# A change to a kernel

A Trainium2 kernel in raw Bass for eight cores. Each change is traced through the code before it is run; then its result is given, and at the end why.

## The inputs

From the reference program:

~~~python
kernel_name = 'mk_macaron_d1_jaxref_1024_4acb8f'
def setup_inputs(seed: int = 0):
    np.random.seed(seed)
    _w = jnp.asarray
    def _L0_attn_setup():
        import jax, jax.numpy as jnp
        import numpy as np
        N_HEADS = 16
        key = jax.random.key(seed)
        k1, k2 = jax.random.split(key)
        B, N, D = (2, 2048, 1024)
        hidden_states = jax.random.normal(k1, (B, N, D), dtype=jnp.float32)
        std = 0.02 / np.sqrt(2.0 * 24 * D)
        queries_weight = jax.random.normal(k2, (D, D), dtype=jnp.float32) * std
        return {'hidden_states': hidden_states, 'queries_weight': queries_weight}
    _L0_attn_in = _L0_attn_setup()
    def _L0_ffn_setup():
        import jax, jax.numpy as jnp
        import numpy as np
        B, N, D = (4, 2048, 1024)
        SPARSITY = 0.01
        key = jax.random.key(seed)
        k1, k2, k3 = jax.random.split(key, 3)
        x = jax.random.normal(k1, (B, N, D), dtype=jnp.float32)
        spatial = jax.random.normal(k2, (D, D), dtype=jnp.float32) * 0.02
        freq = jnp.fft.fft(spatial, axis=-1)
        k = int(D * SPARSITY)
        mag = jnp.abs(freq)
        kth = jax.lax.top_k(mag, k)[0][:, -1:]
        w_sparse = jnp.where(mag >= kth, freq, 0.0 + 0j)
        bias = jax.random.normal(k3, (D,), dtype=jnp.float32) * 0.01
        return {'x': x, 'w_freq_real': jnp.real(w_sparse).astype(jnp.float32), 'w_freq_imag': jnp.imag(w_sparse).astype(jnp.float32), 'bias': bias}
    _L0_ffn_in = _L0_ffn_setup()
    _d = {
        "L0_attn_hidden_states": _L0_attn_in["hidden_states"],
        "L0_attn_queries_weight": _L0_attn_in["queries_weight"],
        "L0_ffn_w_freq_real": _L0_ffn_in["w_freq_real"],
        "L0_ffn_w_freq_imag": _L0_ffn_in["w_freq_imag"],
        "L0_ffn_bias": _L0_ffn_in["bias"],
    }
    _x0 = _d["L0_attn_hidden_states"]
    _d["L0_attn_hidden_states"] = jax.random.normal(jax.random.fold_in(jax.random.key(seed), 1), (8, 4096, 1024), dtype=_x0.dtype)
    del _x0
    return _d
~~~

## The kernel

This version passes the check below. Parts that the changes do not touch are left out, as marked.

~~~python
import contextlib
import numpy as np
import concourse.bass as bass
import concourse.mybir as mybir
from concourse.bass_utils import run_bass_kernel_spmd
F32 = mybir.dt.float32
F16 = mybir.dt.float16
F32R = mybir.dt.float32r
BF16 = mybir.dt.bfloat16
AF = mybir.ActivationFunctionType
ALU = mybir.AluOpType
AX = mybir.AxisListType
D = 1024
T = 4096
NG = T // 128
NP = NG // 2
NH = 16
EPS = 1e-5
# ... lines 19 to 24 stand in the diff
for _P in range(NP):
    if _P:
        RING.append((3, 2 * _P - 1))
    if _P < NP - 1:
        RING += [(1, 2 * _P + 2), (1, 2 * _P + 3)]
    RING.append((3, 2 * _P))
RING.append((3, NG - 1))
RPOS = {item: i for i, item in enumerate(RING)}
def build_program():
    nc = bass.Bass("TRN2", target_bir_lowering=False)
    d_x = nc.dram_tensor("x", [T, D], F32, kind="ExternalInput")
    d_wq = nc.dram_tensor("wq", [D, D], F32, kind="ExternalInput")
    d_wra = nc.dram_tensor("wra", [512, D], F32, kind="ExternalInput")
    d_wrb = nc.dram_tensor("wrb", [512, D], F32, kind="ExternalInput")
    d_wia = nc.dram_tensor("wia", [512, D], F32, kind="ExternalInput")
    d_wib = nc.dram_tensor("wib", [512, D], F32, kind="ExternalInput")
    d_bias = nc.dram_tensor("bias", [D], F32, kind="ExternalInput")
    d_tab = nc.dram_tensor("tab", [D, 512], F32, kind="ExternalInput")
    d_mask = nc.dram_tensor("mask128", [128, 128], F32, kind="ExternalInput")
    d_id = nc.dram_tensor("ident", [128, 128], F32, kind="ExternalInput")
    d_out = nc.dram_tensor("out", [T, D], F32, kind="ExternalOutput")
    with contextlib.ExitStack() as S0:
        E0 = S0.enter_context
        with contextlib.ExitStack() as S2:
            ps_all = S2.enter_context(nc.psum_tensor("ps_all", [128, 4096], F32))
        ps_T = E0(nc.psum_tensor("ps_T", [128, 1024], F32))
        ps_A = [E0(nc.psum_tensor("ps_A0", [128, 1024], F32)),
                E0(nc.psum_tensor("ps_A1", [128, 1024], F32))]
        ps_S = E0(nc.psum_tensor("ps_S", [128, 512], F32))
        def sem(name):
            return E0(nc.semaphore(name))
# ... lines 56 to 74 left out
        m_mf = sem("m_mf")
# ... lines 76 to 87 left out
        m_sz = sem("m_sz")
        m_dx = [sem("m_dx%d" % i) for i in range(NSLOT)]
        m_do = [sem("m_do%d" % i) for i in range(NSLOT)]
        m_bn = {k: sem("m_bn%d" % k) for k in (1, 2, 3)}
        m_mv = {k: sem("m_mv%d" % k) for k in (1, 2, 3)}
        m_ve = {k: sem("m_ve%d" % k) for k in (1, 2, 3)}
        m_rs = {k: sem("m_rs%d" % k) for k in (1, 2, 3)}
        m_n = {k: sem("m_n%d" % k) for k in (1, 2, 3)}
        m_b = {k: sem("m_b%d" % k) for k in (1, 3)}
# ... lines 97 to 112 stand in the diff
        gq = E0(nc.sbuf_tensor("gq", [128, 16], F32))
        sexp = E0(nc.sbuf_tensor("sexp", [128, 2], F32))
        snv = E0(nc.sbuf_tensor("snv", [128, 2], F32))
# ... lines 116 to 122 stand in the diff
        with contextlib.ExitStack() as S1:
            E1 = S1.enter_context
            tst = E1(nc.sbuf_tensor("tst", [128, 4096], F32))
# ... lines 126 to 128 left out
            tV = E1(nc.sbuf_tensor("tV", [128, 4096], F32R))
            gX = E1(nc.sbuf_tensor("gX", [128, 8192], F32R))
            gY = E1(nc.sbuf_tensor("gY", [128, 8192], F32R))
            uX = [E1(nc.sbuf_tensor("uX0", [128, 4096], F32R))]
            uY = [E1(nc.sbuf_tensor("uY0", [128, 4096], F32R))]
# ... lines 134 to 138 left out
            uY.append(E1(nc.sbuf_tensor("uY1", [128, 4096], F32R)))
            vc = E1(nc.sbuf_tensor("vc", [128, 1024], F32))
            vt = E1(nc.sbuf_tensor("vt", [128, 2048], F32))
        nA = [E0(nc.sbuf_tensor("nA%d" % j, [128, 1024], F32)) for j in range(2)]
        R = [E0(nc.sbuf_tensor("R%d" % j, [128, 1024], F32)) for j in range(2)]
        with contextlib.ExitStack() as S1:
            wqA = S1.enter_context(nc.sbuf_tensor("wqA", [128, 4096], F32))
        R += [E0(nc.sbuf_tensor("R%d" % j, [128, 1024], F32)) for j in range(2, NSLOT)]
        with contextlib.ExitStack() as S1:
# ... lines 148 to 164 stand in the diff
        wQY = E0(nc.sbuf_tensor("wQY", [128, 8192], F16))
        pU = [E0(nc.sbuf_tensor("pU%d" % j, [128, 1024], F16)) for j in range(2)]
        E0(nc.sbuf_tensor("pad3", [128, 1024], F32))
        pV = [E0(nc.sbuf_tensor("pV%d" % j, [128, 1024], F16)) for j in range(2)]
        sbias = E0(nc.sbuf_tensor("sbias", [128, 1024], F32))
        pU.append(E0(nc.sbuf_tensor("pU2", [128, 1024], F16)))
        pV.append(E0(nc.sbuf_tensor("pV2", [128, 1024], F16)))
        block = E0(nc.Block())
        def tile128(buf, ob, j):
            return buf[:, 1024 * ob + 128 * j:1024 * ob + 128 * (j + 1)]
# ... lines 175 to 178 left out
        def sc_(m, i):
            return scal[:, 6 * m + i:6 * m + i + 1]
        def sy_load(sy, g):
            sy.dma_start(R[g % NSLOT][:, :], d_x[128 * g:128 * (g + 1), :]
                         ).then_inc(m_dx[g % NSLOT], 16)
        @block.sync
        def _(sy):
# ... lines 186 to 221 left out
            for g in range(NG):
                sy.wait_ge(m_e[3], g + 1)
                sy.dma_start(d_out[128 * g:128 * (g + 1), :], R[g % NSLOT][:, :]
                             ).then_inc(m_do[g % NSLOT], 16)
                if g + NSLOT < NG:
                    sy.wait_ge(m_do[g % NSLOT], 16 * (g // NSLOT + 1))
                    sy_load(sy, g + NSLOT)
            for s in range(NSLOT):
                sy.wait_ge(m_do[s], 16 * len(range(s, NG, NSLOT)))
            sy.wait_ge(m_dsm, 32)
            sy.wait_ge(m_dbias, 16)
        def gp_scales(gp, m, undo):
            gp.wait_ge(m_nv, m + 1)
            gp.tensor_scalar(sc_(m, 5), snv[:, m:m + 1], TINY, None,
                             op0=ALU.add).then_inc(m_sc[m], 1)
            gp.wait_ge(m_sc[m], 1)
            gp.tensor_tensor(sc_(m, 0), sc_(m, 5), sexp[:, 0:1], op=ALU.pow).then_inc(m_sc[m], 1)
            gp.tensor_tensor(sc_(m, 1), sc_(m, 5), sexp[:, 1:2], op=ALU.pow).then_inc(m_sc[m], 1)
            gp.wait_ge(m_sc[m], 3)
            gp.tensor_scalar(sc_(m, 2), sc_(m, 0), WS * (SPH - 1.0), None,
                             op0=ALU.mult).then_inc(m_sc[m], 1)
            gp.tensor_scalar(sc_(m, 3), sc_(m, 0), WS * SPH, None,
                             op0=ALU.mult).then_inc(m_sc[m], 1)
            gp.tensor_scalar(sc_(m, 4), sc_(m, 1), undo / WS, None,
                             op0=ALU.mult).then_inc(m_sc[m], 1)
        def gp_rstd(gp, k, g):
            gp.wait_ge(m_mv[k], g + 1)
# ... lines 249 to 256 stand in the diff
            r = R[g % NSLOT]
            gp.wait_ge(m_n[k], g + 1)
            gp.tensor_tensor(r[:, :], r[:, :], sbias[:, :], op=ALU.add).then_inc(m_b[k], 1)
        @block.gpsimd
        def _(gp):
            gp.memset(s_ones[:, :], 1.0).then_inc(m_ones, 1)
            gp.memset(sexp[:, 0:1], -0.5).then_inc(m_exp, 1)
            gp.memset(sexp[:, 1:2], 0.5).then_inc(m_exp, 1)
            gp.wait_ge(m_exp, 2)
# ... lines 266 to 272 stand in the diff
            gp.wait_ge(m_bh, 1)
            gp_bias(gp, 1, 0)
# ... lines 275 to 281 stand in the diff
                    gp_bias(gp, 3, 2 * P - 1)
                if P < NP:
                    gp_rstd(gp, 2, 2 * P)
                    gp_rstd(gp, 2, 2 * P + 1)
                if P < NP - 1:
# ... lines 287 to 290 left out
                if P < NP:
                    gp_rstd(gp, 3, 2 * P)
                    gp_bias(gp, 3, 2 * P)
        def pe_transpose(pe, k, g, src):
            pe.wait_ge(m_n[k], g + 1)
            for i in range(8):
                last = pe.matmul(ps_T[:, 128 * i:128 * (i + 1)], src[:, 128 * i:128 * (i + 1)],
                                 sid[:, :], is_transpose=True,
                                 start=(i % 4 == 0), stop=(i % 4 == 3))
            last.then_inc(m_t[k], 1)
# ... lines 301 to 308 stand in the diff
            for kb in range(8):
                for h in range(2):
                    pe.matmul(ps_A[a][:, 512 * h:512 * (h + 1)], u[:, 128 * kb:128 * (kb + 1)],
                              wMX[:, 1024 * kb + 512 * h:1024 * kb + 512 * (h + 1)],
                              start=(kb == 0), stop=False)
            pe.wait_ge(m_pv[k], g + 1)
            for kb in range(8):
                for h in range(2):
                    last = pe.matmul(ps_A[a][:, 512 * h:512 * (h + 1)],
                                     v[:, 128 * kb:128 * (kb + 1)],
# ... lines 319 to 385 stand in the diff
                pe.wait_ge(m_tu, y + 1)
                pe.wait_ge(m_tv, y + 1)
                pe.wait_ge(m_gx, 4 * y + 4)
                pe.wait_ge(m_gy, 4 * y + 4)
                for b in range(8):
# ... lines 391 to 393 left out
                    for r in range(4 * y, 4 * y + 4):
                        pe.matmul(bank(b), tile128(gX, r, b), tU[:, 512 * r:512 * (r + 1)],
                                  start=(r == 4 * y), stop=False)
                        last = pe.matmul(bank(b), tile128(gY, r, b),
                                         tV[:, 512 * r:512 * (r + 1)],
                                         start=False, stop=(r == 4 * y + 3))
                    last.then_inc(m_u, 1)
# ... lines 401 to 406 left out
            for at in range(4):
# ... lines 408 to 411 left out
                for n, (x, y) in enumerate(((0, 0), (1, 0), (0, 1), (1, 1))):
                    b = bank(4 * (at % 2) + n)
                    for r in range(4 * y, 4 * y + 4):
# ... lines 415 to 417 left out
                        last = pe.matmul(b, uY[x][:, a0:a0 + 128], tV[:, 512 * r:512 * (r + 1)],
                                         start=False, stop=(r == 4 * y + 3))
                last.then_inc(m_v, 1)
# ... lines 421 to 423 left out
            pe.matmul(ps_A[0][:, 0:8], s_ones[:, :], gq[:, 8:16], start=True,
                      stop=True).then_inc(m_nm, 1)
            pe_transpose(pe, 1, 0, nA[0])
            pe_t_read(pe, 1, 0)
            pe_transpose(pe, 1, 1, nA[1])
            pe.wait_ge(m_nv, 2)
            pe.wait_ge(m_vt, 8)
            pe.wait_ge(m_mx, 8)
            pe.wait_ge(m_my, 8)
            for P in range(NP + 1):
# ... lines 434 to 440 stand in the diff
                    pe_transpose(pe, 3, a + 1, nA[1])
                if P < NP:
                    if P:
                        pe.wait_ge(m_e[2], a1)
                    pe_ffn(pe, 1, a1 + 1, 1)
                    if P:
                        pe_t_read(pe, 3, a + 1)
                    else:
                        pe_t_read(pe, 1, 1)
                    pe_transpose(pe, 2, a1, n2[0])
                if P:
# ... lines 452 to 458 stand in the diff
                    pe_transpose(pe, 2, a1 + 1, n2[1])
                if P:
                    if P < NP:
                        pe.wait_ge(m_e[1], a1 + 2)
# ... lines 463 to 516 stand in the diff
                kk, gg = RING[i - 3]
                se.wait_ge(m_f[kk], gg + 1)
            se.activation(pU[i % 3][:, :], ps_T[:, :], AF.Copy,
                          scale=1.0 / SPH).then_inc(m_pu[k], 1)
        def sc_query(se, P, b):
# ... lines 522 to 538 stand in the diff
            se.wait_ge(m_act, 1)
            for y in range(2):
                se.wait_ge(m_dtab, 32)
                se.activation(tU[:, 2048 * y:2048 * (y + 1)], tst[:, 2048 * y:2048 * (y + 1)],
                              AF.Copy, scale=1.0 / SPL).then_inc(m_tu, 1)
            for t in range(4):
                y, m = t // 2, t % 2
                for n, sem_g in enumerate((m_gc, m_gs)):
                    r = 4 * y + 2 * n + m
                    se.wait_ge(sem_g, 3 * (t + 1))
                    se.activation(gX[:, 1024 * r:1024 * (r + 1)],
                                  gf[:, 1024 * n:1024 * (n + 1)], AF.Copy,
                                  scale=SPL - 1.0).then_inc(m_gx, 1)
# ... lines 552 to 554 left out
                    se.activation(vc[:, :], gf[:, 1024 * n:1024 * (n + 1)], AF.Square,
                                  accum_out=gq[:, i:i + 1]).then_inc(m_gq, 1)
            for i in range(16):
# ... lines 558 to 561 left out
                se.activation(uX[x][:, 512 * b:512 * (b + 1)], bank(b), AF.Copy,
                              scale=SPL - 1.0).then_inc(m_ux, 1)
            se.wait_ge(m_dq[0], 64)
            for j in range(4):
                se.activation(wqA[:, 1024 * j:1024 * (j + 1)], wqA[:, 1024 * j:1024 * (j + 1)],
                              AF.Square, accum_out=gq[:, 8 + j:9 + j]).then_inc(m_qq, 1)
            for at in range(4):
# ... lines 569 to 575 left out
                if at == 1:
                    se.wait_ge(m_dq[1], 64)
                    for j in range(4, 8):
                        if j > 4:
                            se.wait_ge(m_qq, j)
                        se.activation(wMX[:, 7168:8192].bitcast(BF16),
                                      wqA[:, 1024 * (j - 4):1024 * (j - 3)], AF.Square,
                                      accum_out=gq[:, 8 + j:9 + j]).then_inc(m_qq, 1)
                se.wait_ge(m_sc[0], 6)
                for n in range(2):
# ... lines 586 to 589 left out
                    se.activation(wMX[:, 1024 * ab:1024 * (ab + 1)],
                                  mst[at % 2][:, 1024 * n:1024 * (n + 1)],
                                  AF.Copy, scale=sc_(0, 2)).then_inc(m_mx, 1)
            sc_round(se, 1, 0)
            sc_round(se, 1, 1)
            se.wait_ge(m_sc[1], 6)
            for j in (4, 5, 6, 7, 0, 1, 2, 3):
                if j == 0:
                    se.wait_ge(m_dq[2], 64)
                se.activation(wQX[:, 1024 * j:1024 * (j + 1)], wqsrc(j),
                              AF.Copy, scale=sc_(1, 2)).then_inc(m_qx, 1)
# ... lines 601 to 608 stand in the diff
                    sc_round(se, 1, a2)
                if P < NP:
                    sc_query(se, P, 0)
                    sc_query(se, P, 1)
                if P < NP - 1:
# ... lines 614 to 644 stand in the diff
                q0 = 128 * (g % 2)
                t3 = ps_T[:, :].rearrange("p (f q) -> p f q", q=128)
                u3 = qU[:, :].rearrange("p (f q) -> p f q", q=256)
                v3 = qV[:, :].rearrange("p (f q) -> p f q", q=256)
# ... lines 649 to 654 stand in the diff
                                    ps_T[:, :], op0=ALU.mult,
                                    op1=ALU.add).then_inc(m_pv[k], 1)
        def ve_ffn(ve, k, g, a):
# ... lines 658 to 678 stand in the diff
                ve.wait_ge(m_tu, y + 1)
                ve.scalar_tensor_tensor(tV[:, 2048 * y:2048 * (y + 1)],
                                        tU[:, 2048 * y:2048 * (y + 1)].bitcast(F32), 1.0 - SPL,
                                        tst[:, 2048 * y:2048 * (y + 1)], op0=ALU.mult,
                                        op1=ALU.add).then_inc(m_tv, 1)
            for t in range(4):
# ... lines 685 to 692 left out
                ve.tensor_tensor(f_re, re_a, re_b, op=ALU.add).then_inc(m_fold, 1)
                ve.tensor_tensor(f_im, im_a, im_b, op=ALU.add).then_inc(m_fold, 1)
                ve.wait_ge(m_fold, nf + 2)
                ve.tensor_tensor(re_a, re_a, re_b, op=ALU.subtract).then_inc(m_fold, 1)
                ve.tensor_tensor(im_a, im_a, im_b, op=ALU.subtract).then_inc(m_fold, 1)
# ... lines 698 to 710 left out
                for n, (sem_g, p_c, p_s) in enumerate(((m_gc, f_re, f_im), (m_gs, im_a, re_a))):
# ... lines 712 to 714 left out
                    ve.tensor_tensor(g4[:, :, 0, :], c3[:, 0, :, :], c3[:, 1, :, :],
                                     op=ALU.add).then_inc(sem_g, 1)
                    if n == 0:
                        ve.tensor_tensor(g4[:, :, 1, :], s3[:, 1, :, :], s3[:, 0, :, :],
                                         op=ALU.subtract).then_inc(sem_g, 1)
                    else:
                        ve.tensor_tensor(g4[:, :, 1, :], s3[:, 0, :, :], s3[:, 1, :, :],
                                         op=ALU.subtract).then_inc(sem_g, 1)
                    ve.wait_ge(sem_g, 3 * t + 2)
                    ve.tensor_tensor(gf[:, 1024 * n + 256:1024 * n + 257], p_c[:, 0:1],
                                     p_c[:, 512:513], op=ALU.subtract).then_inc(sem_g, 1)
                    ve.wait_ge(sem_g, 3 * t + 3)
                for n in range(2):
                    r = 4 * (t // 2) + 2 * n + t % 2
                    ve.wait_ge(m_gx, 2 * t + n + 1)
                    ve.scalar_tensor_tensor(gY[:, 1024 * r:1024 * (r + 1)],
                                            gf[:, 1024 * n:1024 * (n + 1)], SPL,
                                            gX[:, 1024 * r:1024 * (r + 1)].bitcast(F32),
                                            op0=ALU.mult, op1=ALU.subtract).then_inc(m_gy, 1)
            for i in range(16):
                x, b = i // 8, i % 8
                ve.wait_ge(m_ux, i + 1)
                ve.scalar_tensor_tensor(uY[x][:, 512 * b:512 * (b + 1)], bank(b), SPL,
                                        uX[x][:, 512 * b:512 * (b + 1)].bitcast(F32),
                                        op0=ALU.mult, op1=ALU.subtract).then_inc(m_uy, 1)
            ve.wait_ge(m_nm, 1)
# ... lines 741 to 747 stand in the diff
                b0 = 2048 * (at % 2)
                v3 = ps_all[:, b0:b0 + 1024].rearrange("p (x c) -> p x c", x=2)
# ... lines 750 to 755 left out
                ve.tensor_tensor(t4[:, :, 0, :], v3, c3, op=ALU.add).then_inc(m_vt, 1)
                ve.tensor_tensor(t4[:, :, 1, :], v3, c3, op=ALU.subtract).then_inc(m_vt, 1)
# ... lines 758 to 761 left out
                ve.tensor_tensor(m2[:, 0:1024], vt[:, 0:1024], vt[:, 1024:2048],
                                 op=ALU.add).then_inc(m_mf, 1)
                ve.tensor_tensor(m2[:, 1024:2048], vt[:, 0:1024], vt[:, 1024:2048],
                                 op=ALU.subtract).then_inc(m_mf, 1)
                for n in range(2):
# ... lines 767 to 770 left out
                    ve.scalar_tensor_tensor(wMY[:, 1024 * ab:1024 * (ab + 1)],
                                            m2[:, 1024 * n:1024 * (n + 1)], sc_(0, 3),
                                            wMX[:, 1024 * ab:1024 * (ab + 1)],
                                            op0=ALU.mult, op1=ALU.subtract).then_inc(m_my, 1)
            ve.wait_ge(m_nm, 2)
            ve.tensor_reduce(snv[:, 1:2], ps_A[0][:, 0:8], axis=AX.X,
                             op=ALU.add).then_inc(m_nv, 1)
            ve_rest(ve, 1, 0)
            ve_rest(ve, 1, 1)
            for i, j in enumerate((4, 5, 6, 7, 0, 1, 2, 3)):
# ... lines 781 to 786 left out
                ve.scalar_tensor_tensor(wQY[:, 1024 * j:1024 * (j + 1)], wqsrc(j), sc_(1, 3),
                                        wQX[:, 1024 * j:1024 * (j + 1)],
                                        op0=ALU.mult, op1=ALU.subtract).then_inc(m_qy, 1)
            ve.wait_ge(m_dsm, 32)
            for P in range(NP + 1):
# ... lines 792 to 820 stand in the diff
                        ve.wait_ge(m_t[1], 1)
                    ve_norm(ve, 1, a2, nA[0])
# ... lines 823 to 826 left out
                    ve_norm(ve, 1, b2, nA[1])
                if P:
                    ve_ffn(ve, 3, a, 0)
                if P < NP:
                    ve_rest(ve, 2, b1)
                if P:
# ... lines 833 to 851 stand in the diff
    if "mask" not in _DFT_CACHE:
        even, odd, a = np.arange(0, 512, 2), np.arange(1, 512, 2), np.arange(512)
        rows = []
        for ks in (even, odd):
            ang = (2.0 * np.pi / D) * np.mod(np.outer(ks, a), D)
            rows += [np.cos(ang), np.sin(ang)]
        sign = 1.0 - 2.0 * (a % 2)
        rows[0][0], rows[1][0] = (1.0 + sign) / 2, (1.0 - sign) / 2
        _DFT_CACHE["tab"] = (np.concatenate(rows, 0) / 32.0).astype(np.float32)
# ... lines 861 to 864 left out
def kernel(L0_attn_hidden_states, L0_attn_queries_weight,
# ... lines 866 to 870 left out
    bias = np.ascontiguousarray(np.asarray(L0_ffn_bias, dtype=np.float32))
# ... lines 872 to 892 left out
~~~

## The check

Each version is built for the chip and then run in the instruction-level simulator with its race detector on. The run must end, and the outputs must be finite and agree with the reference within bounds. A version can fail by a data race, a semaphore race, a deadlock, NaN or inf, wrong values, a read of memory that it has not written, or a refusal by the build. The simulator fills memory that was never written with NaN and refuses most reads of bytes that still belong to an earlier tile.

## Change 1, to the kernel above

~~~diff
--- before.py
+++ after.py
@@ -19,6 +19,7 @@
 SPL = 128.0
 SPH = 80.0
 WS = 256.0
+QK = 1.0 / 512.0
 TINY = 1e-36
 NSLOT = 6
 RING = [(1, 0), (1, 1)]
@@ -97,16 +98,23 @@
         m_t = {k: sem("m_t%d" % k) for k in (1, 2, 3)}
         m_pu = {k: sem("m_pu%d" % k) for k in (1, 2, 3)}
         m_pv = {k: sem("m_pv%d" % k) for k in (1, 2, 3)}
-        m_k = sem("m_k")
+        m_vu = sem("m_vu")
+        m_vv = sem("m_vv")
         m_f = {k: sem("m_f%d" % k) for k in (1, 3)}
         m_e = {k: sem("m_e%d" % k) for k in (1, 2, 3)}
         m_q = sem("m_q")
-        m_qe = sem("m_qe")
+        m_px = sem("m_px")
+        m_py = sem("m_py")
         m_s = sem("m_s")
         m_ma = sem("m_ma")
+        m_ax = sem("m_ax")
+        m_ay = sem("m_ay")
         m_st = sem("m_st")
-        m_stc = sem("m_stc")
+        m_su = sem("m_su")
+        m_sv = sem("m_sv")
+        m_in = sem("m_in")
         m_o = sem("m_o")
+        m_mu = {k: sem("m_mu%d" % k) for k in (2, 3)}
         s_ones = E0(nc.sbuf_tensor("s_ones", [128, 128], F32))
         smask = E0(nc.sbuf_tensor("smask", [128, 128], F32))
         sid = E0(nc.sbuf_tensor("sid", [128, 128], F32))
@@ -116,7 +124,7 @@
         scal = E0(nc.sbuf_tensor("scal", [128, 12], F32))
         bnst = {k: [E0(nc.sbuf_tensor("bnst%d%d" % (k, j), [128, 12], F32)) for j in range(2)]
                 for k in (1, 2, 3)}
-        mv = {k: [E0(nc.sbuf_tensor("mv%d%d" % (k, j), [128, 2], F32)) for j in range(2)]
+        mv = {k: [E0(nc.sbuf_tensor("mv%d%d" % (k, j), [128, 4], F32)) for j in range(2)]
               for k in (1, 2, 3)}
         rstd = {k: [E0(nc.sbuf_tensor("rstd%d%d" % (k, j), [128, 2], F32)) for j in range(2)]
                 for k in (1, 2, 3)}
@@ -148,17 +156,21 @@
             wqB = S1.enter_context(nc.sbuf_tensor("wqB", [128, 4096], F32))
         qU = E0(nc.sbuf_tensor("qU", [128, 2048], F16))
         qV = E0(nc.sbuf_tensor("qV", [128, 2048], F16))
-        E0(nc.sbuf_tensor("pad0", [128, 1024], F32))
-        sK = E0(nc.sbuf_tensor("sK", [128, 2048], F32))
-        sQ = E0(nc.sbuf_tensor("sQ", [128, 2048], F32))
-        sS = E0(nc.sbuf_tensor("sS", [128, 1024], F32))
+        sqj = E0(nc.sbuf_tensor("sqj", [128, 1024], F32))
+        qX = E0(nc.sbuf_tensor("qX", [128, 2048], F16))
+        qY = E0(nc.sbuf_tensor("qY", [128, 2048], F16))
+        sX = [E0(nc.sbuf_tensor("sX%d" % j, [128, 2048], F16)) for j in range(2)]
+        sY = [E0(nc.sbuf_tensor("sY%d" % j, [128, 2048], F16)) for j in range(2)]
         wMX = E0(nc.sbuf_tensor("wMX", [128, 8192], F16))
-        E0(nc.sbuf_tensor("pad1", [128, 4096], F32))
+        vU = [E0(nc.sbuf_tensor("vU%d" % j, [128, 1024], F16)) for j in range(2)]
+        vV = [E0(nc.sbuf_tensor("vV%d" % j, [128, 1024], F16)) for j in range(2)]
+        sU = E0(nc.sbuf_tensor("sU", [128, 1024], F16))
+        sV = E0(nc.sbuf_tensor("sV", [128, 1024], F16))
         wMY = E0(nc.sbuf_tensor("wMY", [128, 8192], F16))
         with contextlib.ExitStack() as S1:
             mst = [S1.enter_context(nc.sbuf_tensor("mst%d" % j, [128, 2048], F32))
                    for j in range(2)]
-        sc = E0(nc.sbuf_tensor("sc", [128, 2048], F32))
+        sM = [E0(nc.sbuf_tensor("sM%d" % j, [128, 1024], F32)) for j in range(2)]
         n2 = [E0(nc.sbuf_tensor("n2%d" % j, [128, 1024], F32)) for j in range(2)]
         wQX = E0(nc.sbuf_tensor("wQX", [128, 8192], F16))
         E0(nc.sbuf_tensor("pad2", [128, 4096], F32))
@@ -249,8 +261,12 @@
             if g >= 2:
                 gp.wait_ge(m_n[k], g - 1)
             r2 = rstd[k][g % 2]
-            gp.tensor_scalar(r2[:, 0:1], mv[k][g % 2][:, 1:2], EPS, None,
-                             op0=ALU.add).then_inc(m_ve[k], 1)
+            if k == 1:
+                gp.tensor_scalar(r2[:, 0:1], mv[k][g % 2][:, 1:2], EPS, None,
+                                 op0=ALU.add).then_inc(m_ve[k], 1)
+            else:
+                gp.tensor_scalar(r2[:, 0:1], mv[k][g % 2][:, 2:3], 1.0 / D, EPS,
+                                 op0=ALU.mult, op1=ALU.add).then_inc(m_ve[k], 1)
             gp.wait_ge(m_ve[k], g + 1)
             gp.tensor_tensor(r2[:, 1:2], r2[:, 0:1], sexp[:, 0:1], op=ALU.pow).then_inc(m_rs[k], 1)
         def gp_bias(gp, k, g):
@@ -266,7 +282,7 @@
             gp_rstd(gp, 1, 0)
             gp_rstd(gp, 1, 1)
             gp_scales(gp, 0, 0.5)
-            gp_scales(gp, 1, 1.0)
+            gp_scales(gp, 1, 1.0 / QK)
             gp.wait_ge(m_dbias, 16)
             gp.tensor_scalar(sbias[:, :], sbias[:, :], 0.5, None,
                              op0=ALU.mult).then_inc(m_bh, 1)
@@ -275,7 +291,8 @@
             gp_bias(gp, 1, 1)
             gp.wait_ge(m_qx, 8)
             gp.wait_ge(m_qy, 8)
-            gp.memset(sS[:, :], 0.0).then_inc(m_sz, 1)
+            gp.memset(sU[:, :], 0.0).then_inc(m_sz, 1)
+            gp.memset(sV[:, :], 0.0).then_inc(m_sz, 1)
             for P in range(NP + 1):
                 if P:
                     gp_rstd(gp, 3, 2 * P - 1)
@@ -301,8 +318,6 @@
         def pe_t_read(pe, k, g):
             pe.wait_ge(m_pu[k], g + 1)
             pe.wait_ge(m_pv[k], g + 1)
-            if k == 2:
-                pe.wait_ge(m_k, g + 1)
         def pe_ffn(pe, k, g, a):
             u, v = pU[RPOS[k, g] % 3], pV[RPOS[k, g] % 3]
             pe.wait_ge(m_pu[k], g + 1)
@@ -319,67 +334,73 @@
                                      wMY[:, 1024 * kb + 512 * h:1024 * kb + 512 * (h + 1)],
                                      start=False, stop=(kb == 7))
             last.then_inc(m_f[k], 1)
-        def pe_query(pe, P, half):
-            for b in range(4):
-                ob = 4 * half + b
-                slot = ps_A[half][:, 256 * b:256 * (b + 1)]
+        def pe_query(pe, P, blocks):
+            for ob in blocks:
+                slot = ps_A[ob // 4][:, 256 * (ob % 4):256 * (ob % 4 + 1)]
                 for kb in range(8):
                     pe.matmul(slot, tile128(wQX, kb, ob), qU[:, 256 * kb:256 * (kb + 1)],
                               start=(kb == 0), stop=False)
-                if half == 0 and b == 0:
-                    pe.wait_ge(m_pv[2], 2 * P + 2)
                 for kb in range(8):
                     last = pe.matmul(slot, tile128(wQY, kb, ob), qV[:, 256 * kb:256 * (kb + 1)],
                                      start=False, stop=(kb == 7))
-                if b % 2:
+                if ob % 2:
                     last.then_inc(m_q, 1)
-        def pe_attention(pe, g):
+        def pe_score(pe, g, w):
             P, j = g // 2, g % 2
-            for w in range(2):
-                dst = (ps_T, ps_A[0])[w]
-                if w and j:
-                    pe.wait_ge(m_ma, 2 * g)
-                for p in range(4 * w, 4 * w + 4):
-                    pe.wait_ge(m_qe, 4 * P + p // 2 + 1)
+            dst = (ps_T, ps_A[0])[w]
+            pe.wait_ge(m_px, 4 * P + 2 * w + 2)
+            pe.wait_ge(m_py, 4 * P + 2 * w + 2)
+            for p in range(4 * w, 4 * w + 4):
+                t0 = 256 * p + 128 * j
+                for n, (kk, qq) in enumerate(((qU, qX), (qV, qY))):
                     for half in range(2):
-                        t0 = 256 * p + 128 * j
                         c0 = 512 * half + 128 * (p % 4)
-                        last = pe.matmul(dst[:, c0:c0 + 128],
-                                         sK[64 * half:64 * half + 64, t0:t0 + 128],
-                                         sQ[64 * half:64 * half + 64, t0:t0 + 128],
-                                         start=(p % 4 == 0), stop=(p % 4 == 3),
-                                         tile_position=(64 * half, 0))
-                last.then_inc(m_s, 1)
-            if j:
-                pe.wait_ge(m_e[2], g)
+                        rows = slice(64 * half, 64 * half + 64)
+                        last = pe.matmul(dst[:, c0:c0 + 128], kk[rows, t0:t0 + 128],
+                                         qq[rows, t0:t0 + 128],
+                                         start=(p % 4 == 0 and n == 0), stop=(p % 4 == 3 and n == 1),
+                                         tile_position=(64 * half, 0), skip_group_check=True)
+            last.then_inc(m_s, 1)
+        def pe_inter(pe, g):
+            j = g % 2
+            pe.wait_ge(m_su, 2 * g)
+            pe.wait_ge(m_sv, 2 * g)
+            for p in range(8):
+                t0 = 256 * p + 128 * j
+                for n, (qq, ss) in enumerate(((qX, sU), (qY, sV))):
+                    last = pe.matmul(ps_A[1][:, 128 * p:128 * (p + 1)], qq[:, t0:t0 + 128],
+                                     ss[:, 128 * p:128 * (p + 1)],
+                                     start=(p % 4 == 0 and n == 0), stop=False,
+                                     skip_group_check=True)
+            last.then_inc(m_in, 1)
+        def pe_state(pe, g):
+            v = n2[g % 2]
             if g:
-                pe.wait_ge(m_stc, 2 * g)
-                for p in range(8):
-                    pe.matmul(ps_A[1][:, 128 * p:128 * (p + 1)],
-                              sQ[:, 256 * p + 128 * j:256 * p + 128 * j + 128],
-                              sS[:, 128 * p:128 * (p + 1)],
-                              start=(p % 4 == 0), stop=False, skip_group_check=True)
-            v = n2[g % 2]
-            if g < NG - 1:
-                for h in range(NH):
-                    p, half = h // 2, h % 2
-                    last = pe.matmul(ps_S[64 * half:64 * half + 64, 64 * p:64 * p + 64],
-                                     v[:, 64 * h:64 * h + 64], v[:, 64 * h:64 * h + 64],
-                                     start=(g == 0 and h < 2), stop=True,
-                                     skip_group_check=not (g == 0 and h == 0),
-                                     tile_position=(0, 64 * half))
-                last.then_inc(m_st, 1)
-            for w in range(2):
-                pe.wait_ge(m_ma, 2 * g + w + 1)
-                for p in range(4 * w, 4 * w + 4):
-                    for half in range(2):
-                        h = 2 * p + half
-                        c0 = 1024 * w + 512 * half + 128 * (p % 4)
-                        last = pe.matmul(ps_A[1][:, 64 * h:64 * h + 64], sc[:, c0:c0 + 128],
-                                         v[:, 64 * h:64 * h + 64],
-                                         start=(g == 0 and h % 8 == 0), stop=(h % 8 == 7),
-                                         skip_group_check=True)
-            last.then_inc(m_o, 1)
+                pe.wait_ge(m_su, 2 * g)
+                pe.wait_ge(m_sv, 2 * g)
+            for h in range(NH):
+                p, half = h // 2, h % 2
+                last = pe.matmul(ps_S[64 * half:64 * half + 64, 64 * p:64 * p + 64],
+                                 v[:, 64 * h:64 * h + 64], v[:, 64 * h:64 * h + 64],
+                                 start=(g == 0 and h < 2), stop=True,
+                                 skip_group_check=not (g == 0 and h == 0),
+                                 tile_position=(0, 64 * half))
+            last.then_inc(m_st, 1)
+        def pe_value(pe, g, w):
+            j = g % 2
+            pe.wait_ge(m_vv, g + 1)
+            pe.wait_ge(m_ay, 4 * (g // 2) + 2 * w + j + 1)
+            for p in range(4 * w, 4 * w + 4):
+                for half in range(2):
+                    h = 2 * p + half
+                    c0 = 1024 * w + 512 * half + 128 * (p % 4)
+                    for n, (aa, vv) in enumerate(((sX, vU), (sY, vV))):
+                        last = pe.matmul(ps_A[1][:, 64 * h:64 * h + 64], aa[j][:, c0:c0 + 128],
+                                         vv[j][:, 64 * h:64 * h + 64],
+                                         start=(g == 0 and h % 8 == 0 and n == 0),
+                                         stop=(h % 8 == 7 and n == 1), skip_group_check=True)
+            if w:
+                last.then_inc(m_o, 1)
         @block.tensor
         def _(pe):
             for y in range(2):
@@ -434,7 +455,7 @@
                 a, a1, a2 = 2 * P - 2, 2 * P, 2 * P + 2
                 if P < NP:
                     if P:
-                        pe.wait_ge(m_ma, 2 * a1)
+                        pe.wait_ge(m_ma, 4 * P)
                     pe_ffn(pe, 1, a1, 0)
                 if P:
                     pe_t_read(pe, 3, a)
@@ -452,7 +473,7 @@
                     if P < NP:
                         pe.wait_ge(m_e[1], a1 + 1)
                     else:
-                        pe.wait_ge(m_ma, 2 * a1)
+                        pe.wait_ge(m_ma, 4 * P)
                     pe_ffn(pe, 3, a, 0)
                 if P < NP:
                     pe_t_read(pe, 2, a1)
@@ -463,54 +484,64 @@
                     else:
                         pe.wait_ge(m_e[2], a1)
                     pe_ffn(pe, 3, a + 1, 1)
-                if P < NP - 1:
+                if P < NP:
                     pe_t_read(pe, 2, a1 + 1)
-                    pe_transpose(pe, 1, a2, nA[0])
-                if P < NP:
+                    if P < NP - 1:
+                        pe_transpose(pe, 1, a2, nA[0])
                     if P == 0:
                         pe.wait_ge(m_qx, 8)
                         pe.wait_ge(m_qy, 8)
-                    pe.wait_ge(m_pu[2], a1 + 2)
                     if P:
                         pe.wait_ge(m_e[3], a + 1)
                     else:
                         pe.wait_ge(m_e[1], 1)
-                    pe_query(pe, P, 0)
-                if P < NP - 1:
-                    pe_t_read(pe, 1, a2)
-                    pe_transpose(pe, 1, a2 + 1, nA[1])
-                if P < NP:
+                    pe_query(pe, P, range(0, 4))
+                    if P < NP - 1:
+                        pe_t_read(pe, 1, a2)
+                        pe_transpose(pe, 1, a2 + 1, nA[1])
                     if P:
                         pe.wait_ge(m_e[3], a + 2)
                     else:
                         pe.wait_ge(m_e[1], 2)
-                    pe_query(pe, P, 1)
+                    pe_query(pe, P, range(4, 6))
                     if P < NP - 1:
                         pe_t_read(pe, 1, a2 + 1)
-                    else:
-                        pe_t_read(pe, 2, a1 + 1)
-                    pe_attention(pe, a1)
-                    pe.wait_ge(m_ma, 2 * a1 + 2)
-                    pe_attention(pe, a1 + 1)
-                    pe.wait_ge(m_ma, 2 * a1 + 3)
+                    pe_score(pe, a1, 0)
+                    pe_query(pe, P, range(6, 8))
+                    pe.wait_ge(m_ma, 4 * P + 1)
+                    pe_score(pe, a1 + 1, 0)
+                    pe_state(pe, a1)
+                    pe_score(pe, a1, 1)
+                    if P:
+                        pe_inter(pe, a1)
+                    pe_value(pe, a1, 0)
+                    pe_value(pe, a1, 1)
+                    pe.wait_ge(m_ma, 4 * P + 3)
+                    pe_score(pe, a1 + 1, 1)
+                    if P < NP - 1:
+                        pe_state(pe, a1 + 1)
+                    pe.wait_ge(m_e[2], a1 + 1)
+                    pe_inter(pe, a1 + 1)
+                    pe_value(pe, a1 + 1, 0)
+                    pe_value(pe, a1 + 1, 1)
                     pe_transpose(pe, 3, a1, nA[0])
         def sc_round(se, k, g):
             se.wait_ge(m_t[k], g + 1)
             if k == 2:
                 t3 = ps_T[:, :].rearrange("p (f q) -> p f q", q=128)
                 u3 = qU[:, :].rearrange("p (f q) -> p f q", q=256)
-                k3 = sK[:, :].rearrange("p (f q) -> p f q", q=256)
                 q0 = 128 * (g % 2)
                 if g >= 2:
                     se.wait_ge(m_q, 4 * (g // 2))
+                    se.wait_ge(m_s, 4 * (g // 2))
                 else:
                     se.wait_ge(m_qy, 8)
                 se.activation(u3[:, :, q0:q0 + 128], t3, AF.Copy,
                               scale=1.0 / SPH).then_inc(m_pu[2], 1)
                 if g >= 2:
-                    se.wait_ge(m_s, 4 * (g // 2))
-                se.wait_ge(m_pv[2], g + 1)
-                se.activation(k3[:, :, q0:q0 + 128], t3, AF.Copy).then_inc(m_k, 1)
+                    se.wait_ge(m_o, g - 1)
+                se.activation(vU[g % 2][:, :], n2[g % 2][:, :], AF.Copy,
+                              scale=1.0 / SPH).then_inc(m_vu, 1)
                 return
             i = RPOS[k, g]
             if i >= 3:
@@ -522,17 +553,35 @@
             se.wait_ge(m_q, 4 * P + b + 1)
             if P:
                 se.wait_ge(m_o, 2 * P)
-            se.activation(sQ[:, 512 * b:512 * (b + 1)],
+            se.activation(qX[:, 512 * b:512 * (b + 1)],
                           ps_A[b // 2][:, 512 * (b % 2):512 * (b % 2 + 1)], AF.Copy,
-                          scale=sc_(1, 4)).then_inc(m_qe, 1)
+                          scale=QK * (SPH - 1.0)).then_inc(m_px, 1)
+        def sc_score(se, g, w):
+            n = 4 * (g // 2) + 2 * w + g % 2
+            se.wait_ge(m_ma, n + 1)
+            if g >= 2:
+                se.wait_ge(m_o, g - 1)
+            se.activation(sX[g % 2][:, 1024 * w:1024 * (w + 1)], sM[n % 2][:, :], AF.Copy,
+                          scale=SPH - 1.0).then_inc(m_ax, 1)
         def sc_state(se, g):
             se.wait_ge(m_st, g + 1)
-            s4 = sS[:, :].rearrange("p (f h c) -> p f h c", h=2, c=64)
+            if g:
+                se.wait_ge(m_in, g)
+            s4 = sU[:, :].rearrange("p (f h c) -> p f h c", h=2, c=64)
             for half in range(2):
                 rows = slice(64 * half, 64 * half + 64)
                 se.activation(s4[rows, :, half, :],
                               ps_S[rows, :].rearrange("p (f c) -> p f c", c=64),
-                              AF.Copy).then_inc(m_stc, 1)
+                              AF.Copy, scale=1.0 / SPH).then_inc(m_su, 1)
+        def sc_var(se, k, g):
+            m = mv[k][g % 2]
+            se.wait_ge(m_e[k - 1], g + 1)
+            if g >= 2:
+                se.wait_ge(m_n[k], g - 1)
+            se.activation(m[:, 1:2], m[:, 0:1], AF.Copy, scale=-1.0 / D).then_inc(m_mu[k], 1)
+            se.wait_ge(m_mu[k], g + 1)
+            se.activation(sqj[:, :], R[g % NSLOT][:, :], AF.Square, bias=m[:, 1:2],
+                          accum_out=m[:, 2:3]).then_inc(m_mv[k], 1)
         @block.scalar
         def _(se):
             se.preload_act_table(AF.Square).then_inc(m_act, 1)
@@ -601,8 +650,12 @@
             for P in range(NP + 1):
                 a1, a2 = 2 * P, 2 * P + 2
                 if P:
+                    sc_var(se, 3, a1 - 1)
+                    sc_round(se, 3, a1 - 2)
                     sc_round(se, 3, a1 - 1)
                 if P < NP:
+                    sc_var(se, 2, a1)
+                    sc_var(se, 2, a1 + 1)
                     sc_round(se, 2, a1)
                     sc_round(se, 2, a1 + 1)
                 if P < NP - 1:
@@ -614,31 +667,38 @@
                     sc_round(se, 1, a2 + 1)
                 if P < NP:
                     sc_query(se, P, 2)
+                    sc_score(se, a1, 0)
                     sc_query(se, P, 3)
                     if P == 0:
-                        se.wait_ge(m_sz, 1)
+                        se.wait_ge(m_sz, 2)
+                    sc_score(se, a1 + 1, 0)
+                    sc_score(se, a1, 1)
                     sc_state(se, a1)
+                    sc_var(se, 3, a1)
+                    sc_score(se, a1 + 1, 1)
                     if P < NP - 1:
                         sc_state(se, a1 + 1)
-                    sc_round(se, 3, a1)
-        def ve_stats(ve, k, g):
-            r, st = R[g % NSLOT], bnst[k][g % 2]
-            if k == 1:
-                ve.wait_ge(m_dx[g % NSLOT], 16 * (g // NSLOT + 1))
-            else:
-                ve.wait_ge(m_e[k - 1], g + 1)
+        def ve_stats(ve, g):
+            r, st = R[g % NSLOT], bnst[1][g % 2]
+            ve.wait_ge(m_dx[g % NSLOT], 16 * (g // NSLOT + 1))
             for h in range(2):
                 ve.bn_stats(st[:, 6 * h:6 * h + 6], r[:, 512 * h:512 * (h + 1)]
-                            ).then_inc(m_bn[k], 1)
-            ve.wait_ge(m_bn[k], 2 * g + 2)
-            ve.bn_aggr(mv[k][g % 2][:, :], st[:, :].rearrange("p (c s) -> p c s", s=6)
-                       ).then_inc(m_mv[k], 1)
+                            ).then_inc(m_bn[1], 1)
+            ve.wait_ge(m_bn[1], 2 * g + 2)
+            ve.bn_aggr(mv[1][g % 2][:, 0:2], st[:, :].rearrange("p (c s) -> p c s", s=6)
+                       ).then_inc(m_mv[1], 1)
         def ve_norm(ve, k, g, dst):
             ve.wait_ge(m_mv[k], g + 1)
             ve.wait_ge(m_rs[k], g + 1)
-            ve.tensor_scalar(dst[:, :], R[g % NSLOT][:, :], mv[k][g % 2][:, 0:1],
-                             rstd[k][g % 2][:, 1:2], op0=ALU.subtract,
-                             op1=ALU.mult).then_inc(m_n[k], 1)
+            m = mv[k][g % 2]
+            if k == 1:
+                ve.tensor_scalar(dst[:, :], R[g % NSLOT][:, :], m[:, 0:1],
+                                 rstd[k][g % 2][:, 1:2], op0=ALU.subtract,
+                                 op1=ALU.mult).then_inc(m_n[k], 1)
+            else:
+                ve.tensor_scalar(dst[:, :], R[g % NSLOT][:, :], m[:, 1:2],
+                                 rstd[k][g % 2][:, 1:2], op0=ALU.add,
+                                 op1=ALU.mult).then_inc(m_n[k], 1)
         def ve_rest(ve, k, g):
             ve.wait_ge(m_pu[k], g + 1)
             if k == 2:
@@ -649,6 +709,10 @@
                 ve.scalar_tensor_tensor(v3[:, :, q0:q0 + 128],
                                         u3[:, :, q0:q0 + 128], 1.0 - SPH, t3,
                                         op0=ALU.mult, op1=ALU.add).then_inc(m_pv[2], 1)
+                ve.wait_ge(m_vu, g + 1)
+                ve.scalar_tensor_tensor(vV[g % 2][:, :], vU[g % 2][:, :], 1.0 - SPH,
+                                        n2[g % 2][:, :], op0=ALU.mult,
+                                        op1=ALU.add).then_inc(m_vv, 1)
                 return
             i = RPOS[k, g] % 3
             ve.scalar_tensor_tensor(pV[i][:, :], pU[i][:, :], 1.0 - SPH,
@@ -658,21 +722,56 @@
             r = R[g % NSLOT]
             ve.wait_ge(m_b[k], g + 1)
             ve.wait_ge(m_f[k], g + 1)
-            ve.scalar_tensor_tensor(r[:, :], ps_A[a][:, :], sc_(0, 4), r[:, :], op0=ALU.mult,
-                                    op1=ALU.add).then_inc(m_e[k], 1)
+            if k == 1:
+                if g >= 2:
+                    ve.wait_ge(m_mu[2], g - 1)
+                ve.scalar_tensor_tensor(r[:, :], ps_A[a][:, :], sc_(0, 4), r[:, :], op0=ALU.mult,
+                                        op1=ALU.add, accum_out=mv[2][g % 2][:, 0:1]
+                                        ).then_inc(m_e[1], 1)
+            else:
+                ve.scalar_tensor_tensor(r[:, :], ps_A[a][:, :], sc_(0, 4), r[:, :], op0=ALU.mult,
+                                        op1=ALU.add).then_inc(m_e[3], 1)
+        def ve_query(ve, P, b):
+            ve.wait_ge(m_px, 4 * P + b + 1)
+            ve.scalar_tensor_tensor(qY[:, 512 * b:512 * (b + 1)],
+                                    ps_A[b // 2][:, 512 * (b % 2):512 * (b % 2 + 1)], QK * SPH,
+                                    qX[:, 512 * b:512 * (b + 1)], op0=ALU.mult,
+                                    op1=ALU.subtract).then_inc(m_py, 1)
         def ve_mask(ve, g, w):
             src = (ps_T, ps_A[0])[w]
-            if g:
-                ve.wait_ge(m_o, g)
-            ve.wait_ge(m_s, 2 * g + w + 1)
-            ve.tensor_tensor(sc[:, 1024 * w:1024 * (w + 1)].rearrange("p (h q) -> p h q", q=128),
+            n = 4 * (g // 2) + 2 * w + g % 2
+            ve.wait_ge(m_s, n + 1)
+            if n >= 2:
+                ve.wait_ge(m_ax, n - 1)
+                ve.wait_ge(m_ay, n - 1)
+            ve.tensor_tensor(sM[n % 2][:, :].rearrange("p (h q) -> p h q", q=128),
                              src[:, :].rearrange("p (h q) -> p h q", q=128),
                              smask[:, :].unsqueeze(1).broadcast_to([128, 8, 128]),
                              op=ALU.mult).then_inc(m_ma, 1)
+        def ve_score(ve, g, w):
+            n = 4 * (g // 2) + 2 * w + g % 2
+            ve.wait_ge(m_ma, n + 1)
+            ve.wait_ge(m_ax, n + 1)
+            ve.scalar_tensor_tensor(sY[g % 2][:, 1024 * w:1024 * (w + 1)], sM[n % 2][:, :], SPH,
+                                    sX[g % 2][:, 1024 * w:1024 * (w + 1)], op0=ALU.mult,
+                                    op1=ALU.subtract).then_inc(m_ay, 1)
+        def ve_state(ve, g):
+            u4 = sU[:, :].rearrange("p (f h c) -> p f h c", h=2, c=64)
+            v4 = sV[:, :].rearrange("p (f h c) -> p f h c", h=2, c=64)
+            for half in range(2):
+                rows = slice(64 * half, 64 * half + 64)
+                ve.wait_ge(m_su, 2 * g + half + 1)
+                ve.scalar_tensor_tensor(v4[rows, :, half, :], u4[rows, :, half, :], 1.0 - SPH,
+                                        ps_S[rows, :].rearrange("p (f c) -> p f c", c=64),
+                                        op0=ALU.mult, op1=ALU.add).then_inc(m_sv, 1)
         def ve_att(ve, g):
             r = R[g % NSLOT]
             ve.wait_ge(m_o, g + 1)
-            ve.tensor_tensor(r[:, :], ps_A[1][:, :], r[:, :], op=ALU.add).then_inc(m_e[2], 1)
+            if g >= 2:
+                ve.wait_ge(m_mu[3], g - 1)
+            ve.scalar_tensor_tensor(r[:, :], ps_A[1][:, :], sc_(1, 4), r[:, :], op0=ALU.mult,
+                                    op1=ALU.add, accum_out=mv[3][g % 2][:, 0:1]
+                                    ).then_inc(m_e[2], 1)
         @block.vector
         def _(ve):
             for y in range(2):
@@ -741,7 +840,7 @@
             ve.tensor_reduce(snv[:, 0:1], ps_all[:, 3584:3592], axis=AX.X,
                              op=ALU.add).then_inc(m_nv, 1)
             for g in range(2):
-                ve_stats(ve, 1, g)
+                ve_stats(ve, g)
             for g in range(2):
                 ve_norm(ve, 1, g, nA[g])
             for at in range(4):
@@ -792,29 +891,29 @@
                 a, b, a1, b1, a2, b2 = [2 * P - 2 + i for i in range(6)]
                 if P:
                     ve_att(ve, b)
-                    ve_stats(ve, 3, b)
                     ve_rest(ve, 3, a)
+                if P < NP - 1:
+                    ve_stats(ve, a2)
+                if P:
                     ve_norm(ve, 3, b, nA[1])
                 if P < NP:
                     ve_ffn(ve, 1, a1, 0)
-                    ve_stats(ve, 2, a1)
                 if P:
                     ve_rest(ve, 3, b)
+                if P < NP - 1:
+                    ve_stats(ve, b2)
                 if P < NP:
                     if P:
-                        ve.wait_ge(m_o, a1 - 1)
+                        ve.wait_ge(m_st, a1 - 1)
                     ve_norm(ve, 2, a1, n2[0])
                     ve_ffn(ve, 1, b1, 1)
-                    ve_stats(ve, 2, b1)
                     if P:
                         ve.wait_ge(m_q, 4 * P)
                     ve_rest(ve, 2, a1)
                     if P:
-                        ve.wait_ge(m_o, a1)
+                        ve.wait_ge(m_st, a1)
                     ve_norm(ve, 2, b1, n2[1])
                 if P < NP - 1:
-                    ve_stats(ve, 1, a2)
-                    ve_stats(ve, 1, b2)
                     if P:
                         ve.wait_ge(m_t[3], a + 1)
                     else:
@@ -833,19 +932,31 @@
                     ve_ffn(ve, 3, b, 1)
                 if P < NP - 1:
                     ve_rest(ve, 1, a2)
+                if P < NP:
+                    ve_query(ve, P, 0)
+                    ve_query(ve, P, 1)
+                if P < NP - 1:
                     ve_rest(ve, 1, b2)
                 if P < NP:
+                    ve_query(ve, P, 2)
                     ve_mask(ve, a1, 0)
+                    ve_score(ve, a1, 0)
+                    ve_query(ve, P, 3)
+                    ve_mask(ve, b1, 0)
                     ve_mask(ve, a1, 1)
+                    ve_score(ve, b1, 0)
+                    ve_score(ve, a1, 1)
+                    ve_state(ve, a1)
                     ve_att(ve, a1)
-                    ve_mask(ve, b1, 0)
                     ve_mask(ve, b1, 1)
-                    ve_stats(ve, 3, a1)
+                    ve_score(ve, b1, 1)
                     if P < NP - 1:
                         ve.wait_ge(m_t[1], a2 + 1)
                     else:
                         ve.wait_ge(m_t[3], a1 - 1)
                     ve_norm(ve, 3, a1, nA[0])
+                    if P < NP - 1:
+                        ve_state(ve, b1)
     return nc
 _DFT_CACHE = {}
 def _consts():
~~~

### Trace

1. Hunks in order.
- Constant `QK`; `m_k`, `m_qe`, `m_stc` replaced by about a dozen semaphores; `mv` widened to 4 columns.
- SBUF: `pad0`, `sK`, `sQ`, `sS`, `pad1`, `sc` out; `sqj`, `qX/qY`, `sX/sY`, `vU/vV`, `sU/sV`, `sM` in.
- GpSimd: variance from `mv[:,2:3]` for k=2,3; undo `1.0 / QK`; two memsets.
- PE: `m_k` wait gone; query by block list; attention split into score, inter, state, value; main loop reordered.
- ACT: `sc_round(2)` makes `vU`; `sc_query`, `sc_score`, `sc_state`, `sc_var`; `sc_round(3, a1)` moved to the next trip.
- DVE: stats only for k=1 and earlier; accumulator outputs; `ve_query`, `ve_score`, `ve_state`; mask order changed.

2. Space. The first group removed is 4096+8192+8192+4096 = 24576 bytes; added 4096+4096+4096+8192+8192 = 28672. The second removes 16384 and adds 4096+4096+2048+2048 = 12288. Both totals are 40960, so `wMY` stays and `wMX` moves up 4096. `sM` equals `sc` at 8192. `wMX` now covers 4096 bytes of old `pad1`; some staging sizes there are left out, so which dead staging lies beneath is not fully visible. The move stays between the old `wMX` start and `wMY`.

3. `sqj` and `qX` lie over `wqB` (qU, qV, sqj, qX are its four 4096-byte quarters). Can `sqj` overwrite weights DVE still reads? `sc_var(2,0)` waits `m_e[1]` 1, incremented by a DVE instruction behind the whole wQY loop, and VectorE's queue is FIFO. `qX` follows `m_q`, whose PE waits `m_qx` 8 and `m_qy` 8. Protected.

4. Arithmetic. With u = x/80+e and X = 79q+d, u·X + (x-79u)(80q-X) = xq + 80ed: the split is sound. Keys use qU/qV with qX/qY; values sX/sY with vU/vV; state qX/qY with sU/sV. Every path carries QK once, and `ve_att` multiplies by `sc_(1,4)`, which holds 1/QK. With weights normalised by total norm, q is near 8 in PSUM, 79·QK·q near 1.2; the state diagonal reaches about 4096/80 = 51. FP16 holds these.

5. LN statistics. The accumulator gives the sum of the finished row, `m[:,1]` = -sum/D, Square with that bias accumulates into `m[:,2]`, and GpSimd forms `/D + EPS`. `ve_norm` adds the negative mean. WAR at g=2: `ve_ffn` waits `m_mu[2]` 1, and `sc_var(2,2)` waits `m_n[2]` 1, which implies `m_rs` 1 and so GpSimd's read. The Square reads its bias only after `m_mu` g+1. Consecutive writes of `sqj`: var(2,b1) waits `m_e[1]` b1+1, behind norm(2,a1), which waited `m_mv[2]`; var(2,a1) sits behind norm(3,b) likewise. Ordered.

6. PSUM scores. Half 0 writes columns 0-511 and half 1 512-1023, so each row tile owns a bank, as the Trainium skill's PSUM page demands. `start` occurs at p%4==0, n==0 only; later columns have clear bits and overwrite, then n=1 adds. Inter starts once per bank and value continues it; at g=0 value starts at h%8==0, n==0. Correct.

7. Masks. n = 4P+2w+j gives (a1,0),(b1,0),(a1,1),(b1,1), and both PE and DVE use that order. PE reuses ps_T after `m_ma` 4P+1 and ps_A0 after 4P+3; the next `pe_ffn` waits 4P. `sM` reuse at n waits `m_ax` and `m_ay` n-1, exactly the readers of n-2. `sX` waits `m_o` g-1; `sY` inherits that through `m_ax`.

8. Queries. The removed `m_pv[2]` wait is replaced by `pe_t_read(pe, 2, a1 + 1)` on every trip. pe_score w=0 needs blocks 0-1 (columns below 1024): `m_px`, `m_py` 4P+2. Score w=1 waits 4P+4, freeing ps_A0 and also ps_A1 for inter or value. At P=15 ps_T is free through that same t_read.

9. State. inter(g) increments `m_in` to g; `sc_state(g)` waits g, so `sU` is not overwritten early, and `sV` follows `m_su`. `pe_state(g)` waits 2g from both copies. g=0: ACT waits `m_sz` 2. Does anything collide in ps_S? DVE half 0 starts at `m_su` 2g+1 while ACT may read half 1: one bank, partitions 0-63 against 64-127. The PSUM page says different quadrants of one bank may be accessed together, measured clean. A checker that judged by whole bank would differ; this remains a small doubt.

10. `n2` and `vU`. The weaker wait `m_st` a1-1 covers state(a1-2); value no longer reads `n2`; ACT's vU read precedes `m_vu`, waited for by DVE's own vV. `qU` reuse adds `m_s` 4·(g//2); `vU` waits `m_o` g-1. Covered.

11. Deadlock at P=1. DVE att(1) needs value(1), whose scores were produced on the previous trip. ACT var(3,1) waits for that att, then rounds (3,0), (3,1); the latter waits `m_f[1]` 3, an FFN PE issues first. var(2,2) and var(2,3) wait `m_e[1]` 3 and 4; DVE reaches ffn(1,3) after norm(2,2) without needing round(2). stats(4) and stats(5) need only loads: slots 4 and 5 are first loads, and at P=2 slot 0 depends on ffn(3,0), finished on trip 1.

12. Later on the trip: ACT query 2, score(a1,0), query 3 match DVE query 2, mask, score, query 3. PE's query(6,8) precedes the `m_ma` wait. `ve_state(a1)` needs inter(a1), which lies before value and after score(a1,1), whose `m_py` 4P+4 DVE has already supplied. att(a1) then releases var(3,a1) and inter(b1); state(b1) ends both queues. P=16: var(3,31), rounds (3,30), (3,31), then both FFNs. At P=0, stats(2) needs the early load, whose guarding lines are left out.

13. Operand rules. Each vector instruction takes at most one PSUM tensor, accumulators are FP32, and `ve_state`'s SBUF and PSUM inputs start on the same partition. GpSimd touches SBUF only. `sc_(1,4)` on DVE is ready since ACT waited `m_sc[1]` 6 before wQX, which DVE's wQY reads.

14. Weighing. No definite fault appears. The riskiest new access is DVE's read of ps_S rows 0-63 beside ACT's of rows 64-127, closed by `ve.wait_ge(m_su, 2 * g + half + 1)` together with the quadrant rule. Residual risk is the accumulator form and unseen placement lines. The forecast is a pass.

Verdict before the run: it passes the check (chance of passing: 77 in 100).

### Result

The version passed the check. It also gave the right result on a Trainium2 chip.

## Why change 1 passed

A near version failed with a data race:

~~~text
RaceCondition: Single-core race (core 0)
WRITE(mst1) without proper synchronization with prior op READ(uX0) which is PE instruction #194, but this WRITE is only synchronized with PE instructions through #193.
Prior Instruction I-1078 :  PE Matmult out=[dt.float32@ps_all_set:[[4096, 128], [1, 512]]] in=[dt.float32r@tU_set:[[4096, 128], [1, 512]], dt.float32r@uX0_set+256:[[4096, 128], [1, 128]]] start_tensor_calc=True stop_tensor_calc=False tile_size=(128, 128) tile_position=(0, 0) 
[cut]
~~~

From that version to this one:

~~~diff
--- before.py
+++ after.py
@@ -167,5 +167,4 @@
         sU = E0(nc.sbuf_tensor("sU", [128, 1024], F16))
         sV = E0(nc.sbuf_tensor("sV", [128, 1024], F16))
-        E0(nc.sbuf_tensor("pad1", [128, 1024], F32))
         wMY = E0(nc.sbuf_tensor("wMY", [128, 8192], F16))
         with contextlib.ExitStack() as S1:
~~~

The fragile place is the address of `mst1`, staging allocated right after `wMY`, in space shared with setup buffers whose scopes are closed, though `uX0` is still being read when `mst1` is written. The kernel before the change held 24576 bytes of `pad0`, `sK`, `sQ`, `sS` and 16384 of `pad1` around `wMX`: 40960. This version holds 28672 of `sqj`, `qX`, `qY`, `sX`, `sY` and 12288 of `vU`, `vV`, `sU`, `sV`: again 40960. So `wMY` and both `mst` buffers keep their place relative to the setup buffers.

The near version adds only `E0(nc.sbuf_tensor("pad1", [128, 1024], F32))`, which pushes them up 4096 bytes. Its message reports WRITE(mst1) against a PE READ(uX0), ordered only through PE instruction #193 while the read is #194. The read is `uX0_set+256` with `tU`, likely a later trip of `for at in range(4)`; the writer is likely the DVE fold into `m2`. That write follows earlier PE work but not the remaining `uX0` reads, so it is safe only where `mst1` does not share those bytes. No added semaphore protects it; the layout does.

The deciding rule comes from code and message: buffers reusing bytes across closed scopes need order for every reader, and the reported write is ordered only through PE instruction #193, short of the `uX0` read at #194.

The trace in hindsight. The forecast was right. Step 2 decided it: 24576 + 16384 and 28672 + 12288 are both 40960, so `mst1` keeps clear of the unfinished `uX0` reads. It did not name that pair, and step 14 called the `ps_S` access riskiest. Step 2 leaves out that six `mv` tiles grow 8 bytes each; later buffers and the setup buffers follow them together.

Step 2 (staging under the moved `wMX`), step 12 (the guard of the early load) and step 14 rested on left-out lines. The pass settles these for the checker, with step 9's doubt about ACT and DVE in one bank on different quadrants; the chip run also gave the right result.

To carry over. When buffers are added, removed or resized ahead of an allocation that reuses bytes from a closed scope, sum the bytes before and after and check which old readers each later buffer now lies over. Whether or not the sum changes, every such reader needs order that covers its last read, such as a wait.
